# A change to a kernel

A Trainium2 kernel in raw Bass for eight cores. Each change is traced through the code before it is run; then its result is given, and at the end why.

## The inputs

From the reference program:

~~~python
kernel_name = 'mk_cond_seq_d2_seqx_r4_e12c2b'
~~~

The reference program's inputs, by name, type and shape, before any split over the cores:

~~~text
x: float32 [8, 512, 288]
cond_1152: float32 [8, 288]
L0_cond_W_qkv: float32 [288, 864]
L0_cond_b_qkv: float32 [864]
L0_cond_W_proj: float32 [288, 288]
L0_cond_b_proj: float32 [288]
L0_cond_W_fc1: float32 [288, 1152]
L0_cond_b_fc1: float32 [1152]
L0_cond_W_fc2: float32 [1152, 288]
L0_cond_b_fc2: float32 [288]
L0_cond_W_ada: float32 [288, 1728]
L0_cond_b_ada: float32 [1728]
L1_cond_ln1_w: float32 [288]
L1_cond_ln1_b: float32 [288]
L1_cond_wq: float32 [288, 288]
L1_cond_wk: float32 [288, 288]
L1_cond_wv: float32 [288, 288]
L1_cond_wo: float32 [288, 288]
L1_cond_wo_b: float32 [288]
L1_cond_ln2_w: float32 [288]
L1_cond_ln2_b: float32 [288]
L1_cond_fc1_w: float32 [288, 1152]
L1_cond_fc1_b: float32 [1152]
L1_cond_fc2_w: float32 [1152, 288]
L1_cond_fc2_b: float32 [288]
L1_cond_ada_w: float32 [288, 1728]
L1_cond_ada_b: float32 [1728]
~~~

## The kernel

This version passes the check below. Parts that the changes do not touch are left out, as marked.

~~~python
import numpy as np
import concourse.bass as bass
from concourse import mybir
from contextlib import ExitStack
F32 = mybir.dt.float32
F32R = mybir.dt.float32r
ALU = mybir.AluOpType
ACT = mybir.ActivationFunctionType
AX = mybir.AxisListType
CORES, LAYERS = 8, 2
TOK, C, HEADS = 512, 288, 16
HD = C // HEADS
FF = 4 * C
P = 128
TT = TOK // P
# ... lines 16 to 22 stand in the diff
HP = HEADS // 2
SIDE = 64
# ... lines 25 to 29 left out
QK_UNITS = (((0, 0, 6), (0, 6, 6)), ((0, 12, 4), (1, 12, 4)), ((1, 0, 6), (1, 6, 6)))
# ... lines 31 to 33 left out
GROUP = 4
GROUPS = HEADS // GROUP
# ... lines 36 to 38 left out
PER_GROUP = 2 * GROUP
NS = 2 * GROUPS * PER_GROUP
AHEAD = 13
BLOCKS = NS // GROUP
MX_RING = 4
W_RING = 3
SCALE = float(HD) ** -0.5
EPS = (1e-6, 1e-5)
(W_QKV0, W_QKV1, W_QKV_TAIL, W_PROJ, W_PROJ_TAIL, W_FC1_0, W_FC1_1, W_FC1_TAIL,
 W_FC2_0, W_FC2_1, W_FC2_2) = range(11)
CHUNKS = 11
TAILS = (W_QKV_TAIL, W_PROJ_TAIL, W_FC1_TAIL)
GATED = {W_PROJ: 0, W_PROJ_TAIL: 0, W_FC2_0: 1, W_FC2_1: 1, W_FC2_2: 1}
# ... lines 52 to 55 left out
    which, first, _ = QK_UNITS[unit][tile]
    return which, first // 2 + lp
def stack_of(which, p):
# ... lines 59 to 164 stand in the diff
    for t in range(-AHEAD, NS):
        if t >= 0:
# ... lines 167 to 176 left out
    for n in range(BLOCKS):
        at[GROUP * n + 5 if n < BLOCKS - 1 else NS].append(("pv", layer, n))
        if n % 2:
            end = GROUP * n + 6 if n < BLOCKS - 1 else NS
            at[end].append(("o_out", layer, n // 2))
            at[end + 1].append(("ot", layer, n // 2))
            at[end + 2].append(("o_norm", layer, n // 2))
# ... lines 184 to 195 stand in the diff
WIDE_BANKS = (6, 7, 0, 1, 2, 3, 4)
# ... lines 197 to 224 left out
        elif s[0] in ("qk", "sel", "v", "proj", "fc1", "fc2", "ot", "mx", "ada_row", "ada_t", "ada_gate"):
            add(lin, *s)
bank_units()
def two_layers(nc, x_in, cond, mask_in, ident_in, W, out):
    ctx = ExitStack()
    with ctx:
        def sb(name, shape, dt=F32):
            return ctx.enter_context(nc.sbuf_tensor(name, list(shape), dt))
        def sem(name):
            return ctx.enter_context(nc.semaphore(name))
        def sems(name, count):
            return [sem(f"{name}{n}") for n in range(count)]
# ... lines 237 to 245 left out
        sel = sb("sel", (P, 2, 2, 3, P), F32R)
# ... lines 247 to 259 stand in the diff
        veps = sb("veps", (P, 2, HT))
        rstd = sb("rstd", (P, 2, HT))
# ... lines 262 to 268 stand in the diff
        ada_bufs = [a.rearrange("p (k n) -> p k n", k=3)
                    for a in (probs_flat[:, 0:6 * C], probs_flat[:, 6 * C:12 * C], uf[:, 0:6 * C])]
        def ada_buf(layer, pair):
# ... lines 272 to 278 stand in the diff
        ln_wb = sb("ln_wb", (P, 4, 3))
# ... lines 280 to 282 left out
        bank_done, bank_free = sems("bank_done", NBANK), sems("bank_free", NBANK)
        const_in, lomask_in, cond_in, x_in_sem, ln_in = sem("const_in"), sem("lomask_in"), sem("cond_in"), sems("x_in", 2), sem("ln_in")
        zeroed, v_ones, sel_step, sel_set, qk_ones = sem("zeroed"), sem("v_ones"), sem("sel_step"), sem("sel_set"), sem("qk_ones")
        cond_exp, cond_step, ada_in, b2_in = sem("cond_exp"), sem("cond_step"), sems("ada_in", 3), sem("b2_in")
        ada_step, gate_ready = sem("ada_step"), sem("gate_ready")
# ... lines 288 to 300 stand in the diff
                eng.wait_ge(s, value)
        def bank_to_fill(eng, *unit):
            b, n = BANK[unit]
            wait(eng, bank_free[b], n)
            return ps_bank[b], bank_done[b]
        def bank_filled(eng, *unit):
            b, n = BANK[unit]
            eng.wait_ge(bank_done[b], n + 1)
            return ps_bank[b], bank_free[b]
        def taken_out(eng, *unit):
            b, n = BANK[unit]
            eng.wait_ge(bank_free[b], n + 1)
        def qk_use(layer, h, u):
            units = [s for s in STEPS if s[0] == "qk"]
            return units.index(("qk", layer, h, u))
        def qk_unit_before(n):
            return [s for s in STEPS if s[0] == "qk"][n][1:]
# ... lines 318 to 324 stand in the diff
            return NS // PER_PAIR * layer + m
        def pv_read(eng, layer, n):
            if n % 2 == 0:
                eng.wait_ge(pv_half, BLOCKS // 2 * layer + n // 2 + 1)
# ... lines 329 to 366 left out
        def qkv_over(eng):
            for tt in range(TT):
                taken_out(eng, "v", 0, tt)
# ... lines 370 to 375 stand in the diff
            sp.wait_ge(zeroed, 1)
            sp.dma_start(csil[:, 0, 0:2], cond[0, 0:2 * P].rearrange("(k p) -> p k", p=P), allow_slow_non_contiguous=True).then_inc(cond_in, 16)
            sp.dma_start(csil[0:TAIL, 0, 2:3], cond[0, 2 * P:C].rearrange("(p o) -> p o", o=1)).then_inc(cond_in, 16)
# ... lines 379 to 436 left out
            sp.wait_ge(stored, 16 * TT)
        @block.tensor
        def _(pe):
            mm, tr = nc.tensor.matmul, nc.tensor.transpose
            pairs = [(0, 0), (1, 1), (2, 0), (3, 1), (0, 2), (1, 3)]
            def split_products(ps, left, right):
                for i, (a, w) in enumerate(pairs):
# ... lines 444 to 451 stand in the diff
                def __init__(self, tile, cols):
                    self.tile, self.cols, self.acts = tile, cols, False
                def __call__(self, k):
                    return self.tile[0:P if k < 4 else KT_TAIL, k, self.cols]
            def transposes(src, main, tail):
                ps, done = bank_to_fill(pe, *main)
                for f in range(2):
                    for i in range(HT):
                        last = tr(ps[:, HALF * f + P * i:HALF * f + P * (i + 1)], src[:, i, P * f:P * (f + 1)], ident[:, :])
# ... lines 461 to 467 stand in the diff
                kind, args = step[0], step[1:]
# ... lines 469 to 482 left out
                elif kind == "ada_gate":
# ... lines 484 to 491 left out
                    last.then_inc(done, 1)
                elif kind == "ada_t":
                    layer, pair = args
                    n = 32 * len(ADA_ROWS[pair])
                    taken_out(pe, "ada_row", layer, pair)
# ... lines 497 to 503 stand in the diff
                    transposes(xn, ("tr_main",) + args, ("tr_tail",) + args)
                elif kind == "qk":
                    layer, h, u = args
                    pe.wait_ge(lo_done[0], 2 * (2 * layer + h + 1))
                    weights_ready(pe, layer, W_QKV_TAIL)
                    ps, done = bank_to_fill(pe, *step)
# ... lines 510 to 516 stand in the diff
                    u, both = STACKS[e]
# ... lines 518 to 520 left out
                    ps, done = bank_to_fill(pe, *step)
                    for b, (tile, lp) in enumerate(both):
# ... lines 523 to 525 left out
                        last = mm(half, sel[:, which, 1, lp, :], qk_lo[:, r, tile, :], start=False, stop=True)
                    last.then_inc(done, 1)
                elif kind == "v":
                    layer, tt = args
# ... lines 530 to 536 stand in the diff
                    h, p, qt, i = s // 32, s // 4 % HP, s // 2 % 2, s % 2
# ... lines 538 to 566 left out
                elif kind == "pv":
# ... lines 568 to 584 left out
                    last.then_inc(bank_done[PV_BANK] if kk else pv_half, 1)
                elif kind == "ot":
                    layer, g = args
                    taken_out(pe, "pv", layer, g)
                    ps, done = bank_to_fill(pe, *step)
                    for i in range(HT):
                        last = tr(ps[:, P * i:P * (i + 1)], o_sb[:, P * i:P * (i + 1)], ident[:, :])
# ... lines 592 to 598 stand in the diff
                    taken_out(pe, "tro_main", layer, tt // HT)
# ... lines 600 to 606 stand in the diff
                    pe.wait_ge(lo_done[1], 2 * (2 * layer + h + 1))
                    weights_ready(pe, layer, W_FC1_TAIL)
# ... lines 609 to 615 stand in the diff
                    H, i = 2 * layer + tt // HT, tt % HT
                    weights_ready(pe, layer, W_FC2_2)
                    ps, done = bank_to_fill(pe, *step)
                    for c in range(3):
                        if c == 1:
                            pe.wait_ge(hid_lo_pool, H + 1)
# ... lines 622 to 629 left out
        def _(act):
            fn = nc.scalar.activation
            gelu = (ACT.Gelu_apprx_tanh, ACT.Gelu)
            for step in STEPS:
                kind, args = step[0], step[1:]
                if kind == "ada_c":
                    act.wait_ge(cond_in, 32)
                    fn(csil[:, 1, :], csil[:, 0, :], ACT.Exp, scale=-1.0).then_inc(cond_exp, 1)
                elif kind == "ada_row":
                    layer, pair = args
                    n = 32 * len(ADA_ROWS[pair])
                    if (layer, pair) != (0, 0):
                        bank_filled(act, "ada_t", *((layer, pair - 1) if pair else (layer - 1, 2)))
# ... lines 643 to 651 stand in the diff
                    fn(gate[:, layer, ch // 3, :], ps[:, 0:C], ACT.Copy).then_inc(free, 1)
                elif kind == "w_split" and layer_start(*args):
                    layer, chunk = args
                    act.wait_ge(*chunk_in(layer, chunk))
                    fn(w_qkv[:, chunk, :], stage(layer, chunk)[:, 0:3 * C], ACT.Copy).then_inc(w_high, 1)
                elif kind == "mod":
                    n, layer, h = args
                    before = ln_before(n, layer, h)
                    if before:
                        act.wait_ge(lo_done[before[0]], 2 * (2 * before[1] + before[2] + 1))
                    if (n, layer, h) == (1, 0, 0):
                        bank_filled(act, "ada_t", 1, 2)
                    if layer == 0:
                        for pair in range(n, 2 * n + 1):
                            taken_out(act, "ada_t", 0, pair)
# ... lines 667 to 676 stand in the diff
                       scale=mod_a[0:r, layer, n, 2:3], bias=mod_b[0:r, layer, n, 2:3]).then_inc(free, 1)
# ... lines 678 to 732 left out
                elif kind == "o_out":
                    layer, g = args
                    G = 2 * GROUPS * layer + g
                    ps, free = bank_filled(act, "pv", layer, g)
                    if G:
                        bank_filled(act, "ot", *divmod(G - 1, 2 * GROUPS))
                    fn(o_sb[:, :], ps[:, 0:HALF], ACT.Copy).then_inc(free, 1)
# ... lines 740 to 768 stand in the diff
            v.memset(csil[:, :, :], 0.0).then_inc(zeroed, 1)
            v.memset(ln_wb[:, :, :], 0.0).then_inc(zeroed, 1)
# ... lines 771 to 810 stand in the diff
                    dve.wait_ge(cond_exp, 1)
                    v.tensor_scalar(csil[:, 2, :], csil[:, 1, :], 1.0, None, ALU.add).then_inc(cond_step, 1)
# ... lines 813 to 815 left out
                    v.tensor_tensor(csil[:, 3, :], csil[:, 0, :], csil[:, 1, :], ALU.mult).then_inc(cond_step, 1)
# ... lines 817 to 842 left out
                elif kind == "w_split" and args[1] in TAILS:
# ... lines 844 to 853 left out
                        qkv_over(dve)
                    if layer and chunk == W_FC1_TAIL:
                        taken_out(dve, "fc1", 0, 1, PAIRS - 1)
                    if chunk in GATED:
                        dve.wait_ge(gate_ready, layer + 1)
                        v.tensor_tensor(raw, raw, gate[0:rows, layer, 0, :], ALU.mult).then_inc(w_tail_step, 1)
                        dve.wait_ge(w_tail_step, 4 * layer + 2)
                    if rows < KT_TAIL:
                        v.memset(dst[3 * TAIL:KT_TAIL, 4, 0:cols].bitcast(F32), 0.0)
                    v.tensor_copy(dst[0:rows, 4, 0:cols], raw).then_inc(w_tail_step, 1)
                    dve.wait_ge(w_tail_step, 4 * layer + (1, 3, 4)[TAILS.index(chunk)])
# ... lines 865 to 891 stand in the diff
                    rows = HD * QK_UNITS[u][0][2]
                    ps, free = bank_filled(dve, "qk", layer, h, u)
                    dve.wait_ge(qkh_done, n + 1)
                    v.tensor_tensor(qk_lo[0:rows, n % QK_RING, :, :].rearrange("p b n -> p (b n)"), ps[0:rows, :],
                                    qk_hi[0:rows, n % QK_RING, :, :].rearrange("p b n -> p (b n)").bitcast(F32),
                                    ALU.subtract).then_inc(free, 1)
# ... lines 898 to 922 left out
                elif kind == "o_norm":
# ... lines 924 to 929 left out
                    v.reciprocal(osum[:, :, :, :], o[:, :, :, HD:HD + 1]).then_inc(osum_done, 1)
                    dve.wait_ge(osum_done, G + 1)
                    if gg == 0 and G:
                        bank_filled(dve, "tro_tail", *divmod(G // GROUPS - 1, 2))
# ... lines 934 to 953 stand in the diff
                    if kind == "x2":
                        dve.wait_ge(gb_done, 2 * layer + tt // HT + 1)
                    ps, free = bank_filled(dve, "proj" if kind == "x1" else "fc2", layer, tt)
# ... lines 957 to 975 stand in the diff
            g.memset(qk_hi[:, :, :, :].bitcast(F32), 1.0)
# ... lines 977 to 987 left out
            for step in STEPS:
# ... lines 989 to 995 left out
                elif kind == "w_split" and args[1] not in TAILS:
# ... lines 997 to 1012 left out
                    elif chunk == W_PROJ:
                        raw = raw[:, 0:2 * C].rearrange("p (f n) -> p f n", n=C)
                        high, low = w_proj[:, 0:2, :], w_proj[:, 2:4, :]
                    else:
                        dst, cols = (w_qkv, 3 * C) if chunk in (W_QKV0, W_QKV1) else (w_fc1, FF)
                        k = chunk in (W_QKV1, W_FC1_1)
                        raw = raw[:, 0:cols]
                        high, low = dst[:, int(k), :], dst[:, 2 + k, :]
                    if chunk in GATED:
                        pool.wait_ge(gate_ready, layer + 1)
                        gates = gate[:, layer, GATED[chunk]:GATED[chunk] + 1, :].to_broadcast(list(raw.shape))
                        g.tensor_tensor(raw, raw, gates, ALU.mult).then_inc(w_gated, 1)
                        pool.wait_ge(w_gated, 4 * layer + (W_PROJ, W_FC2_0, W_FC2_1, W_FC2_2).index(chunk) + 1)
                    if not layer_start(layer, chunk):
# ... lines 1027 to 1033 stand in the diff
                elif kind == "split" and args[0] == 1:
                    n, layer, h = args
                    pool.wait_ge(xn_ready[1], 2 * layer + h + 1)
                    pool.wait_ge(gate_ready, layer + 1)
                    half = x[:, HT * h:HT * (h + 1), :]
# ... lines 1039 to 1048 stand in the diff
        'L1_cond_ln2_b', 'L1_cond_fc1_w', 'L1_cond_fc1_b', 'L1_cond_fc2_w', 'L1_cond_fc2_b', 'L1_cond_ada_w',
        'L1_cond_ada_b']
# ... lines 1051 to 1057 left out
    def give(name, a, split=False):
        for core, arrays in enumerate(cores):
            arrays[name] = _np.ascontiguousarray(a[core:core + 1] if split else a)
        shape, kind = cores[0][name].shape, _mybir.dt.from_np(cores[0][name].dtype)
# ... lines 1062 to 1083 left out
~~~

## The check

Each version is built for the chip and then run in the instruction-level simulator with its race detector on. The run must end, and the outputs must be finite and agree with the reference within bounds. A version can fail by a data race, a semaphore race, a deadlock, NaN or inf, wrong values, a read of memory that it has not written, or a refusal by the build. The simulator fills memory that was never written with NaN and refuses most reads of bytes that still belong to an earlier tile.

## Change 1, to the kernel above

~~~diff
--- before.py
+++ after.py
@@ -16,7 +16,6 @@
 HALF = TOK // 2
 HT = HALF // P
 TAIL = C - 2 * P
-CREP = 2 * P + 3 * TAIL
 KT_TAIL = 3 * TAIL + 2
 FT = FF // P
 PAIRS = (FT + 1) // 2
@@ -59,106 +58,91 @@
     return next(e for e, (u, ab) in enumerate(STACKS) if any(pair_heads(u, *x) == (which, p) for x in ab))
 def schedule():
     steps = [("ada_c",), ("ada_load", 0, 0), ("w_load", 0, 0), ("w_load", 0, 1), ("w_load", 0, 2), ("consts",),
-             ("ada_load", 0, 1), ("ada_load", 0, 2), ("b2_load",),
-             ("ln", 0, 0, 0), ("w_split", 0, 0), ("w_split", 0, 1), ("w_split", 0, 2),
-             ("tr", 0, 0, 0), ("ada_row", 0, 0), ("ada_t", 0, 0), ("mod", 0, 0, 0), ("split", 0, 0, 0), ("ln", 0, 0, 1)]
-    steps += qk_steps(0, 0) + v_steps(0, 0) + [("w_load", 0, c) for c in FIRST_LOADS]
-    steps += pre_steps(0, 1)[1:] + qk_steps(0, 1)
-    steps += [("ada_gate", 0, 2), ("ada_row", 0, 1), ("ada_t", 0, 1), ("ada_row", 0, 2), ("ada_t", 0, 2), ("ada_gate", 0, 5),
-              ("b2_gate", 0), ("ada_load", 1, 0)]
-    steps += [("w_split", 0, W_PROJ), ("w_split", 0, W_PROJ_TAIL)]
+             ("ada_load", 0, 1), ("ada_load", 0, 2), ("b2_load",)]
+    steps += ln_steps(0, 0, 0) + [("ln_a", 0, 0, 1), ("tr", 0, 0, 0), ("ln_b", 0, 0, 1), ("ada_row", 0, 0), ("ada_t", 0, 0),
+                                  ("mod", 0, 0, 0), ("w_split", 0, 0), ("w_split", 0, 1), ("w_split", 0, 2), ("split", 0, 0, 0),
+                                  ("tr", 0, 0, 1), ("mod", 0, 0, 1), ("split", 0, 0, 1)]
+    steps += [("qk", 0, 0, 2), ("qk_out", 0, 0, 2), ("qk", 0, 1, 2), ("qk_out", 0, 1, 2), ("qk", 0, 0, 0)] + sel_steps(0, 0, 2) + [("ada_gate", 0, 2)]
+    steps += [("qk_out", 0, 0, 0)] + sel_steps(0, 1, 2) + sel_steps(0, 0, 0)
+    steps += [("w_load", 0, c) for c in FIRST_LOADS] + [("ada_load", 1, 0)]
     for layer in range(LAYERS):
         at = attention_steps(layer)
-        extra = {t: [] for t in range(-AHEAD, NS)}
-        for off, step in first_half_rest(layer):
-            extra[off].append(step)
+        more = fill_steps(layer) + early_half(layer) + (list(MODULATION) if layer == 0 else [])
         if layer == 0:
-            for off, step in ADA_AT:
-                extra[off].append(step)
             for c in range(W_PROJ):
-                extra[36 + 4 * c].append(("w_load", 1, c))
-                extra[42 + 4 * c].append(("w_split", 1, c))
-            for c in FIRST_LOADS:
-                extra[58].append(("w_load", 1, c))
+                more += [(36 + 4 * c, ("w_load", 1, c)), (42 + 4 * c, ("w_split", 1, c))]
+            more += [(58, ("w_load", 1, c)) for c in FIRST_LOADS]
         for c, at_load, at_split in LATER_WEIGHTS[layer]:
             if at_load is not None:
-                extra[at_load].append(("w_load", layer, c))
-            extra[at_split].append(("w_split", layer, c))
-        for off, step in early_half(layer):
-            extra[EARLY_AT + off].append(step)
+                more.append((at_load, ("w_load", layer, c)))
+            more.append((at_split, ("w_split", layer, c)))
+        for t, step in more:
+            at[t].append(step)
         steps.append(("attention", layer))
-        for t in range(-AHEAD, NS):
-            steps += at[t] + extra[t]
-        for t in range(NS, NS + 8):
+        for t in range(-AHEAD, NS + 8):
             steps += at[t]
         steps.append(("attention_end", layer))
-        steps += late_steps(layer)
+        steps += boundary(layer)
     return steps
 def layer_start(layer, chunk):
     return layer == 0 and chunk in (W_QKV0, W_QKV1)
 def split_counts(layer, chunk):
     tails = sum(n in TAILS for n in range(chunk + 1))
     return (CHUNKS - len(TAILS)) * layer + chunk + 1 - tails, len(TAILS) * layer + tails
-def pre_steps(layer, h):
-    return [("ln", 0, layer, h), ("tr", 0, layer, h), ("mod", 0, layer, h), ("split", 0, layer, h)]
+def ln_steps(n, layer, h):
+    return [("ln_a", n, layer, h), ("ln_b", n, layer, h)]
+def feed_steps(n, layer, h):
+    return [("tr", n, layer, h), ("mod", n, layer, h), ("split", n, layer, h)]
 def sel_steps(layer, h, unit):
     return [("sel", layer, h, e) for e, (u, _) in enumerate(STACKS) if u == unit]
-def qk_steps(layer, h):
-    if h == 1:
-        return [("qk", layer, h, 2), ("qk_out", layer, h, 2)] + sel_steps(layer, h, 2)
-    return ([("qk", layer, h, 2), ("qk", layer, h, 1), ("qk_out", layer, h, 2)] + sel_steps(layer, h, 2)
-            + [("qk_out", layer, h, 1), ("qk", layer, h, 0)] + sel_steps(layer, h, 1) + [("qk_out", layer, h, 0)]
-            + sel_steps(layer, h, 0))
-def first_half_rest(layer):
-    at = [(-AHEAD, ("v", layer, HT)), (-AHEAD + 1, ("v_out", layer, HT)), (-AHEAD + 1, ("v", layer, HT + 1)),
-          (-AHEAD + 2, ("v_out", layer, HT + 1))]
-    t = -AHEAD + 3
-    for u in (1, 0):
-        at += [(t, ("qk", layer, 1, u)), (t + 1, ("qk_out", layer, 1, u))]
-        t += 3
-        for step in sel_steps(layer, 1, u):
-            at.append((t, step))
-            t += 2
+def spread(t, gap, steps):
+    return [(t + gap * i, s) for i, s in enumerate(steps)]
+def fill_steps(layer):
+    t = -AHEAD
+    at = []
+    if layer == 0:
+        at += [(t, ("qk", layer, 0, 1)), (t + 1, ("qk_out", layer, 0, 1))]
+        at += spread(t + 3, 1, sel_steps(layer, 0, 1))
+        at += spread(t + 1, 1, [("v", layer, 0), ("v", layer, 1)]) + spread(t + 2, 1, [("v_out", layer, 0), ("v_out", layer, 1)])
+    at += [(t + 5, ("qk", layer, 1, 1)), (t + 6, ("qk_out", layer, 1, 1))] + spread(t + 8, 1, sel_steps(layer, 1, 1))
+    at += spread(t + 10, 1, [("v", layer, HT), ("v", layer, HT + 1)]) + spread(t + 11, 1, [("v_out", layer, HT), ("v_out", layer, HT + 1)])
+    at += [(t + 14, ("qk", layer, 1, 0)), (t + 16, ("qk_out", layer, 1, 0))] + spread(t + 18, 2, sel_steps(layer, 1, 0))
     return at
-def v_steps(layer, h):
-    tiles = [HT * h + i for i in range(HT)]
-    return [("v", layer, tt) for tt in tiles] + [("v_out", layer, tt) for tt in tiles]
 def early_half(layer):
-    at = [(0, ("tro", layer, 0)), (1, ("tro_hi", layer, 0)), (1, ("tro_lo", layer, 0)),
-          (3, ("proj", layer, 0)), (4, ("proj", layer, 1)), (5, ("x1", layer, 0)), (6, ("x1", layer, 1)),
-          (7, ("ln", 1, layer, 0)), (11, ("tr", 1, layer, 0)), (13, ("mod", 1, layer, 0)), (14, ("split", 1, layer, 0))]
-    for u in range(PAIRS):
-        at += [(16 + 2 * u, ("fc1", layer, 0, u)), (17 + 2 * u, ("fc1_out", layer, 0, u))]
-    return at
-def late_steps(layer):
-    late = (HT, HT + 1)
-    steps = [("gelu", layer, 0), ("tro", layer, 1), ("tro_hi", layer, 1), ("tro_lo", layer, 1)]
-    steps += [("hsplit", layer, 0, c) for c in range(3)]
-    steps += [("proj", layer, tt) for tt in late] + [("x1", layer, tt) for tt in late]
-    steps += [("ln", 1, layer, 1), ("fc2", layer, 0), ("x2", layer, 0), ("tr", 1, layer, 1), ("mod", 1, layer, 1),
-              ("split", 1, layer, 1), ("fc2", layer, 1), ("x2", layer, 1)]
+    return [(38, ("tro", layer, 0)), (39, ("tro_hi", layer, 0)), (39, ("tro_lo", layer, 0)),
+            (42, ("proj", layer, 0)), (43, ("x1", layer, 0)), (44, ("proj", layer, 1)), (45, ("x1", layer, 1)),
+            (46, ("ln_a", 1, layer, 0)), (48, ("ln_b", 1, layer, 0)), (51, ("tr", 1, layer, 0)), (52, ("mod", 1, layer, 0)),
+            (54, ("split", 1, layer, 0))]
+def fc1_steps(layer, h, units):
+    steps = []
+    for u in units:
+        steps += [("fc1", layer, h, u), ("fc1_out", layer, h, u)]
+    return steps
+def boundary(layer):
     more = layer < LAYERS - 1
+    steps = fc1_steps(layer, 0, (0,)) + [("tro", layer, 1), ("tro_hi", layer, 1), ("tro_lo", layer, 1)]
+    steps += fc1_steps(layer, 0, (1,)) + [("hsplit", layer, 0, 0)]
+    steps += [("proj", layer, HT), ("x1", layer, HT), ("proj", layer, HT + 1), ("x1", layer, HT + 1), ("ln_a", 1, layer, 1)]
+    steps += fc1_steps(layer, 0, (2,)) + [("hsplit", layer, 0, 1), ("ln_b", 1, layer, 1)]
+    steps += fc1_steps(layer, 0, (3, 4)) + [("hsplit", layer, 0, 2), ("tr", 1, layer, 1), ("mod", 1, layer, 1), ("split", 1, layer, 1)]
+    for tt in range(HT):
+        steps += [("fc2", layer, tt), ("x2", layer, tt)]
     if more:
-        steps.append(("ln", 0, layer + 1, 0))
-    for u in range(PAIRS + 1):
-        if u < PAIRS:
-            steps.append(("fc1", layer, 1, u))
-        if u >= 1:
-            steps.append(("fc1_out", layer, 1, u - 1))
+        steps += [("ln_a", 0, layer + 1, 0)]
+    steps += fc1_steps(layer, 1, (0, 1)) + ([("ln_b", 0, layer + 1, 0)] if more else []) + [("hsplit", layer, 1, 0)]
+    steps += fc1_steps(layer, 1, (2,)) + [("hsplit", layer, 1, 1)] + fc1_steps(layer, 1, (3, 4)) + [("hsplit", layer, 1, 2)]
     if more:
-        steps += pre_steps(layer + 1, 0)[1:3]
-    steps += [("hsplit", layer, 1, c) for c in range(3)]
+        steps += feed_steps(0, layer + 1, 0)
+        steps += [("w_split", layer + 1, W_PROJ), ("w_split", layer + 1, W_PROJ_TAIL), ("w_load", layer + 1, W_FC1_1), ("w_load", layer + 1, W_FC1_TAIL)]
+    for tt in range(HT, TT):
+        steps += [("fc2", layer, tt), ("x2", layer, tt)]
     if more:
-        steps += [pre_steps(layer + 1, 0)[3], ("w_split", layer + 1, W_PROJ), ("w_split", layer + 1, W_PROJ_TAIL),
-                  ("w_load", layer + 1, W_FC1_1), ("w_load", layer + 1, W_FC1_TAIL)]
-    if more:
-        qk = qk_steps(layer + 1, 0)
-        steps += [("fc2", layer, HT), ("x2", layer, HT), ("fc2", layer, HT + 1), ("x2", layer, HT + 1)]
-        steps += qk[:6] + [("ln", 0, layer + 1, 1)] + qk[6:] + v_steps(layer + 1, 0)
-        steps += pre_steps(layer + 1, 1)[1:] + qk_steps(layer + 1, 1)
-        steps.append(("w_split", layer + 1, W_FC1_TAIL))
-    else:
-        steps += [("fc2", layer, tt) for tt in late] + [("x2", layer, tt) for tt in late]
+        n = layer + 1
+        steps += [("ln_a", 0, n, 1), ("qk", n, 0, 2), ("qk_out", n, 0, 2), ("qk", n, 0, 0), ("ln_b", 0, n, 1)] + sel_steps(n, 0, 2)
+        steps += [("tr", 0, n, 1), ("mod", 0, n, 1), ("qk_out", n, 0, 0), ("split", 0, n, 1)] + sel_steps(n, 0, 0) + [("qk", n, 0, 1), ("qk_out", n, 0, 1)]
+        steps += [("qk", n, 1, 2), ("qk_out", n, 1, 2)] + sel_steps(n, 0, 1)
+        steps += [("v", n, 0), ("v_out", n, 0), ("v", n, 1), ("v_out", n, 1)] + sel_steps(n, 1, 2)
+        steps.append(("w_split", n, W_FC1_TAIL))
     return steps
 def attention_steps(layer):
     at = {t: [] for t in range(-AHEAD, NS + 8)}
@@ -184,12 +168,12 @@
     return at
 FIRST_LOADS = (W_PROJ, W_PROJ_TAIL, W_FC1_0)
 LATER_WEIGHTS = (
-    ((W_FC1_0, None, -10), (W_FC1_1, -11, -2), (W_FC1_TAIL, -11, 0), (W_FC2_0, -8, 8), (W_FC2_1, 2, 16), (W_FC2_2, 3, 24)),
+    ((W_PROJ, None, -12), (W_PROJ_TAIL, None, -8), (W_FC1_0, None, -8), (W_FC1_1, -12, -2), (W_FC1_TAIL, -8, 6), (W_FC2_0, -6, 13), (W_FC2_1, 2, 18), (W_FC2_2, 8, 24)),
     ((W_FC1_0, None, -12), (W_FC1_1, None, -8), (W_FC2_0, -10, 2), (W_FC2_1, -6, 10), (W_FC2_2, -6, 16)))
-EARLY_AT = 38
-ADA_AT = ((-8, ("ada_row", 1, 0)), (-7, ("ada_load", 1, 1)), (-6, ("ada_t", 1, 0)), (4, ("ada_gate", 1, 2)),
-          (5, ("ada_row", 1, 1)), (6, ("ada_load", 1, 2)), (7, ("ada_t", 1, 1)), (16, ("ada_row", 1, 2)),
-          (17, ("ada_gate", 1, 5)), (18, ("ada_t", 1, 2)), (19, ("b2_gate", 1)))
+MODULATION = ((4, ("ada_row", 0, 1)), (5, ("ada_t", 0, 1)), (8, ("ada_row", 0, 2)), (9, ("ada_t", 0, 2)),
+              (10, ("ada_gate", 0, 5)), (11, ("b2_gate", 0)),
+              (14, ("ada_row", 1, 0)), (15, ("ada_t", 1, 0)), (16, ("ada_load", 1, 1)), (24, ("ada_gate", 1, 2)), (26, ("ada_row", 1, 1)),
+              (27, ("ada_t", 1, 1)), (28, ("ada_load", 1, 2)), (34, ("ada_row", 1, 2)), (35, ("ada_t", 1, 2)), (36, ("ada_gate", 1, 5)), (37, ("b2_gate", 1)))
 STEPS = schedule()
 NBANK = 8
 S1_BANKS, S2_BANKS, PV_BANK, LIN_BANKS = (0, 1, 2), (3, 4), 5, (6, 7)
@@ -247,13 +231,14 @@
         v_sb = sb("v_sb", (P, TT, VPAD))
         probs = sb("probs", (P, 2, GROUP, TOK))
         o_sb = sb("o_sb", (P, HALF))
-        on = sb("on", (P, HT, CREP))
+        on = sb("on", (P, HT, C))
         osum = sb("osum", (P, HT, GROUP, 1))
         hid = sb("hid", (P, 2, FT, HALF), F32R)
         uf = sb("uf", (P, FT * HALF))
-        hact = [sb("hpre", (P, 5, HALF), F32R), sb("hpost", (P, 5, HALF), F32R)]
+        hpre, hpost = sb("hpre", (P, 5, HALF), F32R), sb("hpost", (P, 5, HALF), F32R)
+        hact = [[hpre, hid[:, 0, 0:5, :]], [hpost, hpost]]
         hf = sb("hf", (P, 3, HALF))
-        xn = sb("xn", (P, HT, CREP))
+        xn = sb("xn", (P, HT, C))
         x = sb("residual", (P, TT, C))
         stats = sb("stats", (P, 2, HT, 6))
         mv = sb("mv", (P, 2, HT, 2))
@@ -262,7 +247,7 @@
         neghalf = sb("neghalf", (P, HT))
         mx = sb("mx", (P, MX_RING, 2, 2))
         mx_part = sb("mx_part", (P, MX_RING, 2, 2, 2), F32R)
-        mx_rows = hid[0:4, 0, 0:MX_RING, :]
+        mx_rows = hid[0:4, 1, 0:MX_RING, :]
         ident = sb("ident", (P, P))
         lomask = sb("lomask", (P, 1))
         probs_flat = probs[:, :, :, :].rearrange("p a h n -> p (a h n)")
@@ -272,7 +257,7 @@
             return ada_bufs[2 if layer else pair]
         csil = sb("csil", (P, 4, 3))
         csil_bc = sb("csil_bc", (P, 3, P))
-        ada_rows = hf[0:2 * 32, :, :].rearrange("p k n -> p (k n)")[:, 0:CREP]
+        ada_rows = hf[0:2 * 32, :, :].rearrange("p k n -> p (k n)")[:, 0:C]
         mod_a = sb("mod_a", (P, LAYERS, 2, 3))
         mod_b = sb("mod_b", (P, LAYERS, 2, 3))
         mod_t = sb("mod_t", (P, 3))
@@ -288,13 +273,13 @@
         w_in, w_gated, w_high, w_low = sems("w_in", W_RING), sem("w_gated"), sem("w_high"), sem("w_low")
         w_tail_step, w_tail = sem("w_tail_step"), sem("w_tail")
         ln_step, rstd_done, xn_ready = sems("ln_step", 2), sems("rstd_done", 2), sems("xn_ready", 2)
-        mod_done, hi_done, lo_done = sems("mod_done", 2), sems("hi_done", 2), sems("lo_done", 2)
+        mod_first, hi_done, lo_done = sems("mod_first", 2), sems("hi_done", 2), sems("lo_done", 2)
         qkh_done = sem("qkh_done")
         mx_hi, mx_lo, mx_in = sem("mx_hi"), sem("mx_lo"), sems("mx_in", MX_RING)
         pv_half = sem("pv_half")
-        osum_done, on_ready, tro_hi = sem("osum_done"), sem("on_ready"), sem("tro_hi")
-        gb_done, gelu_done = sem("gb_done"), sem("gelu_done")
-        hid_hi, hid_lo_dve, hid_lo_pool = sem("hid_hi"), sem("hid_lo_dve"), sem("hid_lo_pool")
+        osum_done, tro_hi = sem("osum_done"), sem("tro_hi")
+        gb_done = sem("gb_done")
+        hid_lo_dve, hid_lo_pool = sem("hid_lo_dve"), sem("hid_lo_pool")
         stored = sem("stored")
         def wait(eng, s, value):
             if value > 0:
@@ -318,7 +303,7 @@
         def last_stack(layer, h, u):
             return ("sel", layer, h, max(e for e, (v, _) in enumerate(STACKS) if v == u))
         def ln_before(n, layer, h):
-            norms = [s[1:] for s in STEPS if s[0] == "ln"]
+            norms = [s[1:] for s in STEPS if s[0] == "ln_b"]
             at = norms.index((n, layer, h))
             return norms[at - 1] if at else None
         def pair_no(layer, m):
@@ -370,6 +355,11 @@
             for h in range(2):
                 for u in range(len(QK_UNITS)):
                     taken_out(eng, "qk", 0, h, u)
+        def hidden_low(eng, e, layer, h, c):
+            for u in range(3 * c // 2, (3 * c + 2) // 2 + 1):
+                taken_out(eng, "fc1", layer, h, u)
+            part = uf[:, 3 * HALF * c:3 * HALF * (c + 1)].rearrange("p (f n) -> p f n", n=HALF)
+            return e.tensor_tensor(hid[:, 1, 3 * c:3 * c + 3, :], part, hid[:, 0, 3 * c:3 * c + 3, :].bitcast(F32), ALU.subtract)
         block = ctx.enter_context(nc.Block())
         @block.sync
         def _(sp):
@@ -444,8 +434,8 @@
                     mm(ps, left(a if left.acts else w), right(w if left.acts else a), start=(i == 0), stop=False)
                 return mm(ps, left(4), right(4), start=False, stop=True)
             class Acts:
-                def __init__(self, kind, tok):
-                    self.tile, self.tok, self.acts = hact[kind], tok, True
+                def __init__(self, tile, tok):
+                    self.tile, self.tok, self.acts = tile, tok, True
                 def __call__(self, k):
                     return self.tile[0:P if k < 4 else KT_TAIL, k, self.tok]
             class Weights:
@@ -461,7 +451,7 @@
                 last.then_inc(done, 1)
                 ps, done = bank_to_fill(pe, *tail)
                 for i in range(HT):
-                    last = tr(ps[0:3 * TAIL, P * i:P * (i + 1)], src[:, i, 2 * P:CREP], ident[:, :])
+                    last = tr(ps[0:3 * TAIL, P * i:P * (i + 1)], src[:, i, None, 2 * P:C].to_broadcast([P, 3, TAIL]), ident[:, :])
                 last.then_inc(done, 1)
             pe.wait_ge(const_in, 16)
             for step in STEPS:
@@ -497,7 +487,7 @@
                     ps, done = bank_to_fill(pe, *step)
                     for f in range(2):
                         tr(ps[:, 64 * f:64 * f + n], ada_rows[0:n, P * f:P * (f + 1)], ident[0:n, 0:n])
-                    tr(ps[0:3 * TAIL, 128:128 + n], ada_rows[0:n, 2 * P:CREP], ident[0:n, 0:n]).then_inc(done, 1)
+                    tr(ps[0:3 * TAIL, 128:128 + n], ada_rows[0:n, None, 2 * P:C].to_broadcast([n, 3, TAIL]), ident[0:n, 0:n]).then_inc(done, 1)
                 elif kind == "tr":
                     n, layer, h = args
                     pe.wait_ge(xn_ready[n], 2 * layer + h + 1)
@@ -510,7 +500,7 @@
                     for b, (which, first, heads) in enumerate(QK_UNITS[u]):
                         c0, rows = C * which + HD * first, HD * heads
                         last = split_products(ps[0:rows, HALF * b:HALF * (b + 1)], Weights(w_qkv, slice(c0, c0 + rows)),
-                                              Acts(0, slice(0, HALF)))
+                                              Acts(hact[0][h], slice(0, HALF)))
                     last.then_inc(done, 1)
                 elif kind == "sel":
                     layer, h, e = args
@@ -530,7 +520,7 @@
                     ps, done = bank_to_fill(pe, *step)
                     pe.wait_ge(lo_done[0], 2 * (2 * layer + tt // HT + 1))
                     weights_ready(pe, layer, W_QKV_TAIL)
-                    split_products(ps[:, 0:C], Acts(0, slice(P * (tt % HT), P * (tt % HT + 1))),
+                    split_products(ps[:, 0:C], Acts(hact[0][tt // HT], slice(P * (tt % HT), P * (tt % HT + 1))),
                                    Weights(w_qkv, slice(2 * C, 3 * C))).then_inc(done, 1)
                 elif kind == "s1":
                     layer, s = args
@@ -592,7 +582,7 @@
                     last.then_inc(done, 1)
                 elif kind == "tro":
                     layer, h = args
-                    pe.wait_ge(on_ready, 2 * layer + h + 1)
+                    taken_out(pe, "ot", layer, GROUPS * (h + 1) - 1)
                     transposes(on, ("tro_main",) + args, ("tro_tail",) + args)
                 elif kind == "proj":
                     layer, tt = args
@@ -600,7 +590,7 @@
                     taken_out(pe, "tro_tail", layer, tt // HT)
                     weights_ready(pe, layer, W_PROJ_TAIL)
                     ps, done = bank_to_fill(pe, *step)
-                    split_products(ps[:, 0:C], Acts(1, slice(P * (tt % HT), P * (tt % HT + 1))),
+                    split_products(ps[:, 0:C], Acts(hpre, slice(P * (tt % HT), P * (tt % HT + 1))),
                                    Weights(w_proj, slice(0, C))).then_inc(done, 1)
                 elif kind == "fc1":
                     layer, h, u = args
@@ -609,7 +599,7 @@
                     ps, done = bank_to_fill(pe, *step)
                     for f in range(2 * u, min(2 * u + 2, FT)):
                         last = split_products(ps[:, HALF * (f % 2):HALF * (f % 2 + 1)], Weights(w_fc1, slice(P * f, P * (f + 1))),
-                                              Acts(1, slice(0, HALF)))
+                                              Acts(hpost, slice(0, HALF)))
                     last.then_inc(done, 1)
                 elif kind == "fc2":
                     layer, tt = args
@@ -643,9 +633,7 @@
                     if (layer, pair) == (0, 1):
                         act.wait_ge(lo_done[0], 4)
                     ps, free = bank_filled(act, *step)
-                    fn(ada_rows[0:n, 0:2 * P], ps[0:n, 0:2 * P], ACT.Copy)
-                    fn(ada_rows[0:n, 2 * P:CREP].rearrange("p (r n) -> p r n", n=TAIL),
-                       ps[0:n, None, 2 * P:C].to_broadcast([n, 3, TAIL]), ACT.Copy).then_inc(free, 1)
+                    fn(ada_rows[0:n, :], ps[0:n, 0:C], ACT.Copy).then_inc(free, 1)
                 elif kind == "ada_gate":
                     layer, ch = args
                     ps, free = bank_filled(act, *step)
@@ -667,10 +655,9 @@
                     else:
                         act.wait_ge(ada_step, 3 * (n + 1))
                     ps, free = bank_filled(act, "tr_main", n, layer, h)
-                    for f in range(2):
-                        last = fn(hf[:, f, :], ps[:, HALF * f:HALF * (f + 1)], ACT.Identity,
-                                  scale=mod_a[:, layer, n, f:f + 1], bias=mod_b[:, layer, n, f:f + 1])
-                    last.then_inc(free, 1)
+                    for f, made in enumerate((mod_first[n], free)):
+                        fn(hf[:, f, :], ps[:, HALF * f:HALF * (f + 1)], ACT.Identity,
+                           scale=mod_a[:, layer, n, f:f + 1], bias=mod_b[:, layer, n, f:f + 1]).then_inc(made, 1)
                     ps, free = bank_filled(act, "tr_tail", n, layer, h)
                     r = 3 * TAIL
                     fn(hf[0:r, 2, :], ps[0:r, 0:HALF], ACT.Identity,
@@ -740,29 +727,26 @@
                 elif kind == "tro_hi":
                     layer, h = args
                     ps, _ = bank_filled(act, "tro_main", layer, h)
-                    fn(hact[1][:, 0:2, :].rearrange("p f n -> p (f n)"), ps[:, :], ACT.Copy).then_inc(tro_hi, 1)
+                    fn(hpre[:, 0:2, :].rearrange("p f n -> p (f n)"), ps[:, :], ACT.Copy).then_inc(tro_hi, 1)
                     ps, _ = bank_filled(act, "tro_tail", layer, h)
-                    fn(hact[1][0:3 * TAIL, 4, :], ps[0:3 * TAIL, 0:HALF], ACT.Copy).then_inc(tro_hi, 1)
+                    fn(hpre[0:3 * TAIL, 4, :], ps[0:3 * TAIL, 0:HALF], ACT.Copy).then_inc(tro_hi, 1)
                 elif kind == "fc1_out":
                     layer, h, u = args
                     H = 2 * layer + h
                     if u == 0:
+                        bank_filled(act, "s2", layer, NS - 1)
                         if H:
                             act.wait_ge(hid_lo_dve, 2 * H)
                             act.wait_ge(hid_lo_pool, H)
+                            bank_filled(act, "fc2", *((layer, HT - 1) if h else (layer - 1, TT - 1)))
                         else:
                             taken_out(act, "ada_row", 1, 2)
                             taken_out(act, "ada_gate", 1, 5)
                     ps, free = bank_filled(act, "fc1", layer, h, u)
-                    size = HALF * (min(2 * u + 2, FT) - 2 * u)
-                    fn(uf[:, TOK * u:TOK * u + size], ps[:, 0:size], gelu[layer] if h else ACT.Copy).then_inc(free, 1)
-                elif kind == "gelu" and args[1] == 0:
-                    layer, h = args
-                    for u in range(PAIRS):
-                        taken_out(act, "fc1", layer, h, u)
-                    for c in range(3):
-                        part = uf[:, 3 * HALF * c:3 * HALF * (c + 1)]
-                        fn(part, part, gelu[layer]).then_inc(gelu_done, 1)
+                    f0, f1 = 2 * u, min(2 * u + 2, FT)
+                    size = HALF * (f1 - f0)
+                    fn(uf[:, TOK * u:TOK * u + size], ps[:, 0:size], gelu[layer])
+                    fn(hid[:, 0, f0:f1, :].rearrange("p f n -> p (f n)"), ps[:, 0:size], gelu[layer]).then_inc(free, 1)
         @block.vector
         def _(dve):
             v = nc.vector
@@ -771,40 +755,10 @@
             v.memset(neghalf[:, :], -0.5)
             v.memset(mod_a[:, :, :, :], 0.0)
             v.memset(mod_b[:, :, :, :], 0.0)
-            v.memset(hact[0][96:P, 4, :].bitcast(F32), 1.0)
-            v.memset(hact[1][96:P, 4, :].bitcast(F32), 1.0)
+            v.memset(hpre[96:P, 4, :].bitcast(F32), 1.0)
+            v.memset(hpost[96:P, 4, :].bitcast(F32), 1.0)
             v.memset(v_sb[:, :, :], 0.0).then_inc(v_ones, 1)
             dve.wait_ge(v_ones, 1)
-            def norm(n, layer, h):
-                H = 2 * layer + h
-                st, avg, src = stats[:, n, :, :], mv[:, n, :, :], x[:, HT * h:HT * (h + 1), :]
-                if n == 1:
-                    for tt in range(HT * h, HT * (h + 1)):
-                        taken_out(dve, "proj", layer, tt)
-                elif layer == 0:
-                    dve.wait_ge(x_in_sem[h], 16)
-                else:
-                    for tt in range(HT * h, HT * (h + 1)):
-                        taken_out(dve, "fc2", layer - 1, tt)
-                for i in range(HT):
-                    last = v.bn_stats(st[:, i, :], src[:, i, :])
-                last.then_inc(ln_step[n], 1)
-                dve.wait_ge(ln_step[n], 3 * H + 1)
-                for i in range(HT):
-                    last = v.bn_aggr(avg[:, i, :], st[:, i, :])
-                last.then_inc(ln_step[n], 1)
-                dve.wait_ge(ln_step[n], 3 * H + 2)
-                v.tensor_scalar(veps[:, n, :], avg[:, :, 1], EPS[layer], None, ALU.add).then_inc(ln_step[n], 1)
-                dve.wait_ge(rstd_done[n], H + 1)
-                before = ln_before(n, layer, h)
-                if before:
-                    bank_filled(dve, "tr_tail", *before)
-                for i in range(HT):
-                    v.tensor_scalar(xn[:, i, 0:2 * P], src[:, i, 0:2 * P], avg[:, i, 0:1], rstd[:, n, i:i + 1], ALU.subtract, ALU.mult)
-                    last = v.tensor_scalar(xn[:, i, 2 * P:CREP].rearrange("p (r n) -> p r n", n=TAIL),
-                                           src[:, i, None, 2 * P:C].to_broadcast([P, 3, TAIL]),
-                                           avg[:, i, 0:1], rstd[:, n, i:i + 1], ALU.subtract, ALU.mult)
-                last.then_inc(xn_ready[n], 1)
             for step in STEPS:
                 kind, args = step[0], step[1:]
                 if kind == "ada_c":
@@ -865,27 +819,56 @@
                     stacked = dst[0:rows, 4, 0:cols]
                     v.scalar_tensor_tensor(out=stacked, in0=stacked.bitcast(F32), scalar=lomask[0:rows, 0:1], in1=raw,
                                            op0=ALU.mult, op1=ALU.add).then_inc(w_tail, 1)
-                elif kind == "ln":
-                    norm(*args)
+                elif kind == "ln_a":
+                    n, layer, h = args
+                    H = 2 * layer + h
+                    st, avg = stats[:, n, :, :], mv[:, n, :, :]
+                    for i in range(HT):
+                        tt = HT * h + i
+                        if n == 1:
+                            taken_out(dve, "proj", layer, tt)
+                        elif layer:
+                            taken_out(dve, "fc2", layer - 1, tt)
+                        elif i == 0:
+                            dve.wait_ge(x_in_sem[h], 16)
+                        last = v.bn_stats(st[:, i, :], x[:, tt, :])
+                    last.then_inc(ln_step[n], 1)
+                    dve.wait_ge(ln_step[n], 3 * H + 1)
+                    for i in range(HT):
+                        last = v.bn_aggr(avg[:, i, :], st[:, i, :])
+                    last.then_inc(ln_step[n], 1)
+                    dve.wait_ge(ln_step[n], 3 * H + 2)
+                    v.tensor_scalar(veps[:, n, :], avg[:, :, 1], EPS[layer], None, ALU.add).then_inc(ln_step[n], 1)
+                elif kind == "ln_b":
+                    n, layer, h = args
+                    dve.wait_ge(rstd_done[n], 2 * layer + h + 1)
+                    before = ln_before(n, layer, h)
+                    if before:
+                        bank_filled(dve, "tr_tail", *before)
+                    for i in range(HT):
+                        last = v.tensor_scalar(xn[:, i, :], x[:, HT * h + i, :], mv[:, n, i, 0:1], rstd[:, n, i:i + 1], ALU.subtract, ALU.mult)
+                    last.then_inc(xn_ready[n], 1)
                 elif kind == "split":
                     n, layer, h = args
                     H = 2 * layer + h
+                    tile, r = hact[n][h], 3 * TAIL
+                    if n == 1 and H:
+                        bank_filled(dve, "fc1", *divmod(H - 1, 2), PAIRS - 1)
+                    elif n == 0 and layer:
+                        bank_filled(dve, "fc2" if h else "proj", layer - 1, TT - 1)
+                    if n == 0 and h == 1:
+                        v.memset(tile[96:P, 4, :].bitcast(F32), 1.0)
+                    dve.wait_ge(mod_first[n], H + 1)
+                    v.tensor_copy(tile[:, 0, :], hf[:, 0, :]).then_inc(hi_done[n], 1)
                     taken_out(dve, "tr_main", *args)
+                    v.tensor_copy(tile[:, 1, :], hf[:, 1, :]).then_inc(hi_done[n], 1)
                     taken_out(dve, "tr_tail", *args)
-                    if n == 0 and H:
-                        before = divmod(H - 1, 2)
-                        for tt in range(HT * before[1], HT * (before[1] + 1)):
-                            bank_filled(dve, "v", before[0], tt)
-                        for u in range(len(QK_UNITS)):
-                            bank_filled(dve, "qk", *before, u)
-                    tile, whole, r = hact[n], hf, 3 * TAIL
-                    v.tensor_copy(tile[:, 0:2, :], whole[:, 0:2, :]).then_inc(hi_done[n], 1)
-                    v.tensor_copy(tile[0:r, 4, :], whole[0:r, 2, :]).then_inc(hi_done[n], 1)
-                    dve.wait_ge(hi_done[n], 2 * H + 1)
-                    v.tensor_tensor(tile[:, 2:4, :], whole[:, 0:2, :], tile[:, 0:2, :].bitcast(F32), ALU.subtract).then_inc(lo_done[n], 1)
-                    dve.wait_ge(hi_done[n], 2 * H + 2)
+                    v.tensor_copy(tile[0:r, 4, :], hf[0:r, 2, :]).then_inc(hi_done[n], 1)
+                    dve.wait_ge(hi_done[n], 3 * H + 2)
+                    v.tensor_tensor(tile[:, 2:4, :], hf[:, 0:2, :], tile[:, 0:2, :].bitcast(F32), ALU.subtract).then_inc(lo_done[n], 1)
+                    dve.wait_ge(hi_done[n], 3 * H + 3)
                     mid = tile[TAIL:2 * TAIL, 4, :]
-                    v.tensor_tensor(mid, whole[TAIL:2 * TAIL, 2, :], mid.bitcast(F32), ALU.subtract).then_inc(lo_done[n], 1)
+                    v.tensor_tensor(mid, hf[TAIL:2 * TAIL, 2, :], mid.bitcast(F32), ALU.subtract).then_inc(lo_done[n], 1)
                 elif kind == "qk_out":
                     layer, h, u = args
                     n = qk_use(layer, h, u)
@@ -934,20 +917,16 @@
                     width = GROUP * HD
                     v.tensor_tensor(on[:, :, width * gg:width * (gg + 1)].rearrange("p t (h d) -> p t h d", d=HD),
                                     o[:, :, :, 0:HD], osum[:, :, :, :].to_broadcast([P, HT, GROUP, HD]), ALU.mult).then_inc(free, 1)
-                    if gg == GROUPS - 1:
-                        taken_out(dve, "ot", layer, g)
-                        v.tensor_copy(on[:, :, C:CREP].rearrange("p t (a n) -> p t a n", n=TAIL),
-                                      on[:, :, None, 2 * P:C].to_broadcast([P, HT, 2, TAIL])).then_inc(on_ready, 1)
                 elif kind == "tro_lo":
                     layer, h = args
                     H = 2 * layer + h
                     ps, free = bank_filled(dve, "tro_main", layer, h)
                     dve.wait_ge(tro_hi, 2 * H + 1)
-                    v.tensor_tensor(hact[1][:, 2:4, :].rearrange("p f n -> p (f n)"), ps[:, :],
-                                    hact[1][:, 0:2, :].rearrange("p f n -> p (f n)").bitcast(F32), ALU.subtract).then_inc(free, 1)
+                    v.tensor_tensor(hpre[:, 2:4, :].rearrange("p f n -> p (f n)"), ps[:, :],
+                                    hpre[:, 0:2, :].rearrange("p f n -> p (f n)").bitcast(F32), ALU.subtract).then_inc(free, 1)
                     ps, free = bank_filled(dve, "tro_tail", layer, h)
                     dve.wait_ge(tro_hi, 2 * H + 2)
-                    mid = hact[1][TAIL:2 * TAIL, 4, :]
+                    mid = hpre[TAIL:2 * TAIL, 4, :]
                     v.tensor_tensor(mid, ps[TAIL:2 * TAIL, 0:HALF], mid.bitcast(F32), ALU.subtract).then_inc(free, 1)
                 elif kind in ("x1", "x2"):
                     layer, tt = args
@@ -957,19 +936,8 @@
                     v.tensor_tensor(x[:, tt, :], x[:, tt, :], ps[:, 0:C], ALU.add).then_inc(free, 1)
                 elif kind == "hsplit":
                     layer, h, c = args
-                    H = 2 * layer + h
-                    if h == 0:
-                        dve.wait_ge(gelu_done, 3 * layer + c + 1)
-                        bank_filled(dve, "s2", layer, NS - 1)
-                    else:
-                        for u in range(3 * c // 2, (3 * c + 2) // 2 + 1):
-                            taken_out(dve, "fc1", layer, h, u)
-                    part = uf[:, 3 * HALF * c:3 * HALF * (c + 1)].rearrange("p (f n) -> p f n", n=HALF)
-                    high, low = (hid[:, a, 3 * c:3 * c + 3, :] for a in range(2))
-                    v.tensor_copy(high, part).then_inc(hid_hi, 1)
                     if c != 1:
-                        dve.wait_ge(hid_hi, 3 * H + c + 1)
-                        v.tensor_tensor(low, part, high.bitcast(F32), ALU.subtract).then_inc(hid_lo_dve, 1)
+                        hidden_low(dve, v, layer, h, c).then_inc(hid_lo_dve, 1)
         @block.gpsimd
         def _(pool):
             g = nc.gpsimd
@@ -1027,7 +995,7 @@
                         g.tensor_copy(high, raw).then_inc(w_high, 1)
                     pool.wait_ge(w_high, main)
                     g.tensor_tensor(low, raw, high.bitcast(F32), ALU.subtract).then_inc(w_low, 1)
-                elif kind == "ln":
+                elif kind == "ln_a":
                     n, layer, h = args
                     pool.wait_ge(ln_step[n], 3 * (2 * layer + h + 1))
                     g.tensor_tensor(rstd[:, n, :], veps[:, n, :], neghalf[:, :], ALU.pow).then_inc(rstd_done[n], 1)
@@ -1039,10 +1007,7 @@
                     g.tensor_tensor(half, half, gate_b2[:, layer:layer + 1, :].to_broadcast([P, HT, C]), ALU.add).then_inc(gb_done, 1)
                 elif kind == "hsplit" and args[2] == 1:
                     layer, h, c = args
-                    pool.wait_ge(hid_hi, 3 * (2 * layer + h) + c + 1)
-                    part = uf[:, 3 * HALF * c:3 * HALF * (c + 1)].rearrange("p (f n) -> p f n", n=HALF)
-                    high, low = (hid[:, a, 3 * c:3 * c + 3, :] for a in range(2))
-                    g.tensor_tensor(low, part, high.bitcast(F32), ALU.subtract).then_inc(hid_lo_pool, 1)
+                    hidden_low(pool, g, layer, h, c).then_inc(hid_lo_pool, 1)
 _INS = ['x', 'cond_1152', 'L0_cond_W_qkv', 'L0_cond_b_qkv', 'L0_cond_W_proj', 'L0_cond_b_proj', 'L0_cond_W_fc1',
         'L0_cond_b_fc1', 'L0_cond_W_fc2', 'L0_cond_b_fc2', 'L0_cond_W_ada', 'L0_cond_b_ada', 'L1_cond_ln1_w',
         'L1_cond_ln1_b', 'L1_cond_wq', 'L1_cond_wk', 'L1_cond_wv', 'L1_cond_wo', 'L1_cond_wo_b', 'L1_cond_ln2_w',
~~~

### Trace

**Step 1, the hunks in order.**
- Constants: `CREP` goes.
- `schedule()` is rewritten. `ln` becomes `ln_a`/`ln_b`. qk, sel and v of layer 0 move partly into the attention window. `ada_row` and `ada_t` of pairs 1 and 2, `ada_gate 5` and `b2_gate` of layer 0 move into `MODULATION`. `W_PROJ` and `W_PROJ_TAIL` of layer 0 move into `LATER_WEIGHTS`. `boundary` replaces `late_steps`.
- Buffers: `on`, `xn` and `ada_rows` narrow to C=288. `hact[0][1]` is `hid[:, 0, 0:5, :]`, and `mx_rows` moves to `hid[0:4, 1]`.
- Semaphores: `mod_first` is new; `mod_done`, `on_ready`, `gelu_done` and `hid_hi` go.
- PE: tail transposes read a broadcast view; `Acts` takes a tile; `tro` waits on `ot`.
- ACT: `ada_row` is one copy, `mod` signals per half, `fc1_out` writes both `uf` and `hid[:, 0]`, and the gelu step goes.
- DVE: `norm` is divided in two, `split` has new waits and a memset, and `hsplit` uses `hidden_low`.
- Pool: `ln_a` does the power; `hsplit` uses `hidden_low`.

**Step 2, does every byte of the new h=1 activation tile get written before PE reads it?** TAIL=32, r=96, KT_TAIL=98. `v.memset(tile[96:P, 4, :]...)` covers rows 96 and 97, the copies cover planes 0, 1 and rows 0..95 of plane 4, and the subtractions cover planes 2, 3 and rows 32..63. PE waits `lo_done[0]` at 2*(2*layer+h+1), which the last subtraction reaches. All bytes are written first.

**Step 3, can `hid[:, 0]` be overwritten under a reader?** In layer 0, `fc1_out` u=0 waits for `s2` NS-1, which PE issues after every qk and v; the Trainium skill's PSUM page says matmuls complete in program order. For h=1, `bank_filled(act, "fc2", layer, HT-1)` keeps the gelu write behind the fc2 reads of h=0. In layer 1, `split(0,1,1)` waits for fc2 (0,3). `mx_rows` sits in plane 1, outside the tile. `hidden_low` writes plane 1 only after `taken_out(... "fc1" ...)`, which follows the `s2` wait in ACT's order. No overlap survives.

**Step 4, the unit ranges in `hidden_low`.** c=0 gives units 0,1 (f 0..3, needs 0..2). c=1 gives 1,2 (f 2..5, needs 3..5). c=2 gives 3,4 (f 6..8). The ranges fit. `uf` is reused only after `hid_lo_dve` 2H and `hid_lo_pool` H; each half increments those by 2 and 1.

**Step 5, split counts.** `mod_first[n]` rises once per H and the wait is H+1. `hi_done[n]` rises three times; the waits 3H+2 and 3H+3 match. `hf` is reused after `lo_done` of the preceding norm; the `ln_b` order (0,0,0),(0,0,1),(1,0,0),(1,0,1),(0,1,0)... equals the tr and mod order.

**Step 6, the two-part norm.** `ln_a` raises `ln_step` by 3 per H; Pool waits 3(H+1) and raises `rstd_done`; `ln_b` waits H+1. `xn` is rewritten after `tr_tail` of the preceding norm. `rstd` is rewritten by Pool only after a later DVE `ln_step`, issued after `ln_b`'s reads. It holds.

**Step 7, `tro` without `on_ready`.** `taken_out(pe, "ot", layer, GROUPS * (h + 1) - 1)` waits for group 3 or 7, whose `free` is raised by the `o_norm` multiply that writes `on`. Group 3's `o_norm` is at t=36 and `tro` at 38. The broadcast tail supplies 3*32=96 columns for 96 output rows. Whether the builder takes that two-dimensional free pattern in `transpose` is not settled by the Trainium skill.

**Step 8, where do the gated weights get their signal now?** Before: `("ada_gate", 0, 5), ("b2_gate", 0)` came first, then `("w_split", 0, W_PROJ), ("w_split", 0, W_PROJ_TAIL)`. After: `(W_PROJ, None, -12), (W_PROJ_TAIL, None, -8)`, while `(10, ("ada_gate", 0, 5)), (11, ("b2_gate", 0))` are inside the window. So the splits precede those steps by more than 19 slots.

The waits are unaltered. On Pool, `if chunk in GATED: pool.wait_ge(gate_ready, layer + 1)`. On DVE, `dve.wait_ge(gate_ready, layer + 1)` before `v.tensor_tensor(raw, raw, gate[...])`. `GATED` holds `W_PROJ: 0` and `W_PROJ_TAIL: 0`. With layer=0 both need `gate_ready` at 1.

**Step 9, which step raises `gate_ready`?** `ada_gate` on ACT ends in `fn(gate[:, layer, ch // 3, :], ps[:, 0:C], ACT.Copy).then_inc(free, 1)`, raising only the bank semaphore. The raising line is left out. The printed users narrow it: the threshold is layer+1, one increment per layer. The same wait guards W_FC2, which reads gate row 1 (from `ada_gate` 5), and Pool's `split` n=1, which reads `gate_b2`. An increment that covers all of these comes no earlier than `b2_gate`. The new early `("ada_gate", 0, 2)` readies gate row 0 but, as printed, does not raise `gate_ready`.

**Step 10, the engines run forward under that reading.** Pool reaches `w_split W_PROJ` at t=-12 and waits for `gate_ready` 1. DVE reaches `w_split W_PROJ_TAIL` at t=-8 and waits for the same value. If `b2_gate` is Pool's, it stands behind Pool's own wait. If it is DVE's, it stands behind DVE's own wait. If ACT had it, ACT would need the PE output of t=-8..11, among it `qk(0,1,1)` at t=-8 with `qk_out` at -7; DVE's part of `qk_out`, which frees that bank, is behind its wait, so PE stops too. In each case the increment needs a step queued behind the wait. Layer 1 is different: `b2_gate` 1 is at t=37, before its `W_PROJ` in `boundary`.

**Step 11, remaining places.** `W_FC1_1` load at -12 presumably reuses a ring slot held by the stalled `W_PROJ`; that only lengthens the stall. LIN bank order around `tr` at t=51, `ot` at 51 and `o_norm` at 52 could be tight on two banks, but the `mx` slots are left out and nothing is claimed.

**Step 12, weighing.** The buffer reuse traced in steps 3 to 6, the split counts and the norm order close. The layer-0 projection split now waits for a per-layer signal that the printed evidence places at a step later on the waiting engines. That stop would come early in layer 0's attention, on every schedule, before any output. The one reservation is the unseen increment: were it tied to gate row 0 alone, this wait would be met. The forecast is a hang.

Verdict before the run: it deadlocks (chance of passing: 17 in 100).

### Result

The version was refused by the build.

~~~text
AssertionError: matmul: the stationary operand (lhsT) lowers to [[576, 128], [0, 3], [1, 32]], which must be a [K, M] pattern with exactly one free dimension (got 3 dims including the partition dim); slice or rearrange lhsT so its free dims merge (the compiler back end: "RHS AP can only have one free dimension")
  line 1046, in kernel: two_layers(nc, ap["x"], ap["cond_1152"], ap["low_rows_const"], ap["ident_const"], weights, out)
  line 428, in two_layers: @block.tensor
  line 494, in _: transposes(xn, ("tr_main",) + args, ("tr_tail",) + args)
  line 454, in transposes: last = tr(ps[0:3 * TAIL, P * i:P * (i + 1)], src[:, i, None, 2 * P:C].to_broadcast([P, 3, TAIL]), ident[:, :])
~~~

## Why change 1 failed

Another version passed the same check. Against the failing version (the hunks that bear on the fault; 2 others are left out):

~~~diff
--- before.py
+++ after.py
@@ -451,7 +451,8 @@
                 last.then_inc(done, 1)
                 ps, done = bank_to_fill(pe, *tail)
                 for i in range(HT):
-                    last = tr(ps[0:3 * TAIL, P * i:P * (i + 1)], src[:, i, None, 2 * P:C].to_broadcast([P, 3, TAIL]), ident[:, :])
+                    for r in range(3):
+                        last = mm(ps[TAIL * r:TAIL * (r + 1), P * i:P * (i + 1)], src[:, i, 2 * P:C], ident[:, :], start=True, stop=True)
                 last.then_inc(done, 1)
             pe.wait_ge(const_in, 16)
             for step in STEPS:
@@ -487,7 +488,9 @@
                     ps, done = bank_to_fill(pe, *step)
                     for f in range(2):
                         tr(ps[:, 64 * f:64 * f + n], ada_rows[0:n, P * f:P * (f + 1)], ident[0:n, 0:n])
-                    tr(ps[0:3 * TAIL, 128:128 + n], ada_rows[0:n, None, 2 * P:C].to_broadcast([n, 3, TAIL]), ident[0:n, 0:n]).then_inc(done, 1)
+                    for r in range(3):
+                        last = mm(ps[TAIL * r:TAIL * (r + 1), 128:128 + n], ada_rows[0:n, 2 * P:C], ident[0:n, 0:n], start=True, stop=True)
+                    last.then_inc(done, 1)
                 elif kind == "tr":
                     n, layer, h = args
                     pe.wait_ge(xn_ready[n], 2 * layer + h + 1)
@@ -809,7 +812,7 @@
                     if layer and chunk == W_FC1_TAIL:
                         taken_out(dve, "fc1", 0, 1, PAIRS - 1)
                     if chunk in GATED:
-                        dve.wait_ge(gate_ready, layer + 1)
+                        taken_out(dve, "ada_gate", layer, 2)
                         v.tensor_tensor(raw, raw, gate[0:rows, layer, 0, :], ALU.mult).then_inc(w_tail_step, 1)
                         dve.wait_ge(w_tail_step, 4 * layer + 2)
                     if rows < KT_TAIL:
@@ -987,7 +990,7 @@
                         raw = raw[:, 0:cols]
                         high, low = dst[:, int(k), :], dst[:, 2 + k, :]
                     if chunk in GATED:
-                        pool.wait_ge(gate_ready, layer + 1)
+                        taken_out(pool, "ada_gate", layer, (2, 5)[GATED[chunk]])
                         gates = gate[:, layer, GATED[chunk]:GATED[chunk] + 1, :].to_broadcast(list(raw.shape))
                         g.tensor_tensor(raw, raw, gates, ALU.mult).then_inc(w_gated, 1)
                         pool.wait_ge(w_gated, 4 * layer + (W_PROJ, W_FC2_0, W_FC2_1, W_FC2_2).index(chunk) + 1)
~~~

The builder rejects the tail transpose in `transposes`: `tr(ps[0:3 * TAIL, P * i:P * (i + 1)], src[:, i, None, 2 * P:C].to_broadcast([P, 3, TAIL]), ident[:, :])`. The source is passed as the stationary operand. `xn` is now (P, HT, C), so one partition row is 2 × 288 = 576 elements, and the view lowers to `[[576, 128], [0, 3], [1, 32]]`. A step of 0 over 3 cannot merge with a step of 1 over 32, so two free dimensions remain. The rule, one free dimension for lhsT, comes from the message. In the older kernel `src[:, i, 2 * P:CREP]` was 96 adjacent columns, because `xn` and `on` stored the tail three times; removing `CREP` took that away.

The `ada_t` tail, `ada_rows[0:n, None, 2 * P:C].to_broadcast([n, 3, TAIL])`, has the same form; the message does not name it, so its refusal is likely, not run.

The hunks that replace each of the two with three `mm(...)` calls cure the fault. Each takes the 32-column slice as stationary and `ident` as moving, and writes `ps[TAIL * r:TAIL * (r + 1), ...]`, starting at partitions 0, 32 and 64. The same three copies of the tail result, with one free dimension per operand.

On a chip. The build refuses this version, so no program exists and nothing reaches a chip.

The trace in hindsight. Step 7 reached the line and left it. It counted "3*32=96 columns for 96 output rows" and said the builder's acceptance of the two-dimensional pattern was not settled, then the verdict ignored it. The count was right; the strides were not written out. Here `None` with `to_broadcast` makes a zero-step dimension that cannot merge with the step of 1 over 32. The SBUF page says an operand carries several step and count pairs, so the general encoding does not forbid it. The narrower rule for the stationary operand is in the message; a warning sign in the code was that `CREP` stored the copies physically.

Steps 8 to 10 forecast a hang that this run could not show, and the line that raises `gate_ready` is not printed: `W_PROJ` split at -12 waits on `gate_ready`, while `b2_gate` 0 stands at 11. That is not run. The passing version no longer has that wait: it uses `taken_out(dve, "ada_gate", layer, 2)` and `taken_out(pool, "ada_gate", layer, (2, 5)[GATED[chunk]])`, and ("ada_gate", 0, 2) precedes the window. A build refusal would come before any hang, so the verdict of a deadlock named the wrong failure. Step 8 also miscounts: from -8, `W_PROJ_TAIL` precedes `ada_gate` 5 at 10 by 18 slots and `b2_gate` at 11 by 19, not by more than 19; only `W_PROJ` at -12 does, by 22 and 23.

To carry over. When a change replaces a stored copy with a broadcast view as the stationary operand of a transpose or matmul, write out the step and count pairs and check that the free dimensions merge into one.
